# A change to a kernel

A Trainium2 kernel in raw Bass. Each change is traced through the code before it is run; then its result is given, and at the end why.

## The inputs

The reference program's inputs, by name, type and shape:

~~~text
x: float32 [4, 512, 256]
ctx_1024: float32 [4, 64, 256]
L0_attn_q_weight: float32 [256, 16, 16]
L0_attn_v_weight: float32 [256, 16, 16]
L0_attn_out_w: float32 [256, 256]
L0_attn_out_b: float32 [256]
L0_xattn_Wq: float32 [256, 1024]
L0_xattn_bq: float32 [1024]
L0_xattn_Wk: float32 [256, 1024]
L0_xattn_bk: float32 [1024]
L0_xattn_Wv: float32 [256, 1024]
L0_xattn_bv: float32 [1024]
L0_xattn_Wo: float32 [1024, 256]
L0_xattn_bo: float32 [256]
L0_ffn_Ws: float32 [256, 8]
L0_ffn_bs: float32 [8]
L0_ffn_W1: float32 [8, 256, 1024]
L0_ffn_b1: float32 [8, 1024]
L0_ffn_W2: float32 [8, 1024, 256]
L0_ffn_b2: float32 [8, 256]
~~~

## The kernel

This version passes the check below. Parts that the changes do not touch are left out, as marked.

~~~python
def build_program(nc, A, out):
    import concourse.bass as bass
    from concourse import mybir
    from concourse.alu_op_type import AluOpType as ALU
    from contextlib import ExitStack
    import numpy as np
    F32, F32R, BF16 = mybir.dt.float32, mybir.dt.float32r, mybir.dt.bfloat16
    I32, U32 = mybir.dt.int32, mybir.dt.uint32
    ACT = mybir.ActivationFunctionType
    AX = mybir.AxisListType
    P = 128
    T, B, D = A["x"].shape
    ROWS = T * B
    NT = ROWS // P
    NJ = B // P
    MC = D // P
    HS = A["L0_attn_q_weight"].shape[1]
    HD = D // HS
    CB, CK, _ = A["ctx_1024"].shape
    HX = 16
    DK = A["L0_xattn_Wq"].shape[1] // HX
    HK = HX * CK
    NC = HX * DK // P
    E = A["L0_ffn_Ws"].shape[1]
    CAP = ROWS // E
    F = A["L0_ffn_W1"].shape[2]
    FC = F // P
    NH = CAP // P
    PAIRS = [(0, 1), (0, 2), (0, 3), (2, 3), (1, 3), (1, 2)]
    NP = len(PAIRS)
    NBITS = 30
    SEARCHES = NBITS // 2
    LOW_BITS = 14
    HIGH_ROUNDS = (NBITS - LOW_BITS) // 2
    EPS = 1e-5
    NV = 5
# ... lines 37 to 39 left out
    xn3_dram = nc.dram_tensor("xn3_rows", (ROWS, D), F32, kind="Internal").ap()
    xn3_tiles = xn3_dram.rearrange("(i p) d -> p i d", p=P)
    ctx_rows = A["ctx_1024"].rearrange("b k d -> (b k) d").rearrange("(a p) d -> p a d", p=P)
    chunked = lambda w: w.rearrange("(c p) n -> p c n", p=P)
    wq_s = chunked(A["L0_attn_q_weight"].rearrange("m h d -> m (h d)"))
    wv_s = chunked(A["L0_attn_v_weight"].rearrange("m h d -> m (h d)"))
    ow_s = chunked(A["L0_attn_out_w"])
    class At:
        def __init__(self, i, o, size):
            self.i, self.o, self.size = i, o, size
            self.n = i * size + o
        def __add__(self, k):
            return At(self.i, self.o + k, self.size)
        def within(self, count):
            return not isinstance(self.n, int) or 0 <= self.n < count
        @property
        def slot(self):
            return self.o % 2
        @property
        def uses(self):
            return self.i * (self.size // 2) + self.o // 2
        @property
        def group(self):
            return self.i + self.o // self.size
    def wait(eng, sem, value):
        if isinstance(value, int) and value <= 0:
            return
        eng.wait_ge(sem, value)
    class Order:
        def __init__(self, eng, sem):
            self.eng, self.sem, self.base, self.k = eng, sem, 0, 0
        def __call__(self, ins):
            self.k += 1
            ins.then_inc(self.sem, 1)
            self.eng.wait_ge(self.sem, self.base + self.k)
        def enter(self, i, links):
            self.before, self.links = self.base + self.k, links
            self.base, self.k = self.before + i * links, 0
        def leave(self, rounds):
            assert self.k == self.links, f"{self.k} links in the loop's body"
            self.base, self.k = self.before + rounds * self.links, 0
    ctx = ExitStack()
    with ctx:
        sem = lambda name: ctx.enter_context(nc.semaphore(name))
        def region(tensors, stack=None):
            got = [(stack or ctx).enter_context(nc.sbuf_tensor(n, s, d)) for n, s, d in tensors]
            return got if len(got) > 1 else got[0]
        def overlay(*sets):
            def size(tensors):
                return sum(int(np.prod(s[1:])) * (2 if d == BF16 else 4) for _, s, d in tensors)
            order = sorted(range(len(sets)), key=lambda k: size(sets[k]))
            got = {}
            for k in order[:-1]:
                with ExitStack() as turn:
                    got[k] = [turn.enter_context(nc.sbuf_tensor(n, s, d)) for n, s, d in sets[k]]
            got[order[-1]] = [ctx.enter_context(nc.sbuf_tensor(n, s, d)) for n, s, d in sets[order[-1]]]
            return [got[k] for k in range(len(sets))]
        ident, mask16 = region([("ident", [P, P], F32), ("mask16", [P, P], F32)])
        blk_ones, blk_tri = region([("blk_ones", [P, P], BF16), ("blk_tri", [P, P], BF16)])
        one_col = region([("one_col", [P, 2], F32)])
        neg_half = region([("neg_half", [P, NT], F32)])
# ... lines 101 to 103 left out
        stats, mv, rstd = region([("stats", [P, NT, 6], F32), ("mv", [P, NT, 2], F32), ("rstd", [P, NT], F32)])
# ... lines 105 to 118 left out
        (X,), (onehot, iota_rep, xg) = overlay(
            [("X", [P, NT, D], F32)],
            [("onehot", [P, 2, P, NT], BF16), ("iota_rep", [P, P, NT], BF16), ("xg", [P, 2, NH, D], F32)])
# ... lines 122 to 124 left out
        (G_hi, G_lo), (W1_hi, W1_lo), (_, W1_raw) = overlay(
            [("G_hi", [P, MC, CB, HK], F32R), ("G_lo", [P, MC, CB, HK], F32R)],
            [("W1_hi", [P, MC, 4, F], F32R), ("W1_lo", [P, MC, 4, F], F32R)],
            [("beside1", [P, MC, 4, F], F32), ("W1_raw", [P, MC, 4, F], F32)])
        (H_hi, H_lo), attn, (W2_hi, W2_lo), (_, W2_raw) = overlay(
            [("H_hi", [P, CB, NC, D], F32R), ("H_lo", [P, CB, NC, D], F32R)],
            [("xn1", [P, T, D], F32), ("xnT", [P, MC, T, P], F32), ("q", [P, 2, T, D], F32),
             ("dif0", [P, NP, D], F32), ("sq", [P, NP, D], F32), ("acc", [P, T, D], F32),
             ("wqa", [P, MC, D], F32), ("wva", [P, MC, D], F32),
             ("owa", [P, MC, D], F32), ("owT", [P, MC, D], F32), ("Nw", [P, MC, D], F32),
             ("MTs", [P, MC, P], F32), ("dist", [P, NP, HS], F32),
             ("Wk", [P, MC, HK], F32), ("ctx_sb", [P, 2, D], F32), ("bias_raw", [3 * NC, P], F32),
             ("b1_raw", [E * FC, P], F32),
             ("outb_bc", [P, D], F32), ("Wq", [P, MC, HK], F32)],
            [("W2_hi", [P, 4, FC, D], F32R), ("W2_lo", [P, 4, FC, D], F32R)],
            [("beside2", [P, 4, FC, D], F32), ("W2_raw", [P, 4, FC, D], F32)])
        (xn1, xnT, q, dif0, sq, acc, wqa, wva, owa, owT, Nw, MTs, dist, Wk, ctx_sb,
         bias_raw, b1_raw, outb_bc, Wq) = attn
        dif = [dif0[:], Wq[:].rearrange("p a n -> p (a n)")[:, 0:NP * D].rearrange("p (a n) -> p a n", a=NP)]
        (WqT, mixT, _, ctxT, Wv, Wo), late, ffn = overlay(
            [("WqT", [P, NC, D], F32), ("mixT", [P, MC, T, P], F32), ("room", [P, 2 * D], F32),
             ("ctxT", [P, MC, CB * CK], F32), ("Wv", [P, MC, HK], F32),
# ... lines 147 to 161 left out
        bank = lambda i: ctx.enter_context(nc.psum_tensor(f"bank{i}", [P, 512], F32))
        banks = [bank(0), bank(1)]
        q_banks = ctx.enter_context(nc.psum_tensor("q_banks", [P, T, D], F32))
# ... lines 165 to 169 left out
        ld_x = [sem(f"ld_x{j}") for j in range(NJ)]
        ld = {n: sem(f"ld_{n}") for n in ("cols", "ctx", "wqa", "attw", "outb", "small", "wq", "wk", "wv")}
        xn3_stored = sem("xn3_stored")
        x2_stored = sem("x2_stored")
        ident_ready, mask_ready, consts_ready, ones_ready = (
            sem(n) for n in ("ident_ready", "mask_ready", "consts_ready", "ones_ready"))
        pool_order, dve_order = sem("pool_order"), sem("dve_order")
        full = [sem(f"full{b}") for b in range(8)]
        cols_ready, ctxT_ready, owT_ready, MT_ready, Nw_ready = (
            sem(n) for n in ("cols_ready", "ctxT_ready", "owT_ready", "MT_ready", "Nw_ready"))
        WqT_ready, bq_placed, kv_ready = (
            sem(n) for n in ("WqT_ready", "bq_placed", "kv_ready"))
# ... lines 182 to 184 left out
        var1_ready, rstd1_ready, xn1_ready, xnT_ready, q_ready = (
            sem(n) for n in ("var1_ready", "rstd1_ready", "xn1_ready", "xnT_ready", "q_ready"))
# ... lines 187 to 191 left out
        turns = [("ctxT", 4, ctxT_ready, 1), ("owT", 5, owT_ready, 1), ("MT", 6, MT_ready, 1)]
# ... lines 193 to 196 left out
        G_BANKS = (5, 5, 5, 2, 5, 2, 5, 2)
        def KV_turns(c):
            return [(f"KV{c}", 4, V_ready, c + 1)]
        def G_turns(c):
            return [(f"G{c}{m}", G_BANKS[c] + m, G_ready, MC * c + m + 1) for m in range(MC)]
        def block_turns(what, j):
            bank, by = {"T": (0, xnT_ready), "M": (0, mixT_ready), "q": (2, dif_ready), "y": (0, x1_ready)}[what]
            return [(f"{what}{j}{m}", bank + m, by, j + 1 if what == "q" else 2 * j + m + 1) for m in range(2)]
        turns += block_turns("T", 1) + [("WqT2", 5, WqT_ready, 3)] + block_turns("q", 1)
        turns += [("WqT3", 6, WqT_ready, 4)] + KV_turns(0)
        turns += block_turns("T", 2) + G_turns(0) + KV_turns(1) + block_turns("q", 2)
        turns += block_turns("M", 0) + G_turns(1) + block_turns("y", 0)
        turns += block_turns("T", 3) + KV_turns(2) + block_turns("q", 3)
        turns += block_turns("M", 1) + G_turns(2) + block_turns("y", 1)
        turns += KV_turns(3) + G_turns(3) + block_turns("M", 2) + KV_turns(4) + block_turns("y", 2)
# ... lines 212 to 214 left out
        H_BANKS = ((4, 7), (5, 0), (1, 4), (7, 5), (4, 5), (7, 4), (5, 7), (4, 5))
# ... lines 216 to 220 left out
        for what, b, by, count in turns:
# ... lines 222 to 227 left out
        def bank_free(what):
            b, _, before = where[what]
            if before:
                nc.tensor.wait_ge(*before)
            return banks[b]
        def bank_full(eng, what):
            b, n, _ = where[what]
            eng.wait_ge(full[b], n + 1)
            return banks[b]
        def filled(mm, what):
            mm.then_inc(full[where[what][0]], 1)
        block = ctx.enter_context(nc.Block())
        v3 = lambda ap, a: ap.rearrange("p (a n) -> p a n", a=a)
        raw = lambda ap: ap.bitcast(F32)
        by_chunk = lambda bank: v3(bank[:], MC * CB)
        def of_head(G, c, h):
            return G[:].rearrange("p m b n -> p (m b) n")[:, :, c * P + h * DK:c * P + (h + 1) * DK]
        def bias_load(eng, k, name):
            eng.dma_start(bias_raw[k * NC:(k + 1) * NC, :], A[name].rearrange("(c p) -> c p", p=P)).then_inc(ld["cols"], 16)
        def row_broadcast(ap, n):
            return ap.rearrange("(a n) -> a n", a=1).to_broadcast([P, n])
        def sp_part1(sp):
            def load_x(j):
                sp.dma_start(X[:, j::NJ, :], x_rows[:, j::NJ, :]).then_inc(ld_x[j], 16)
            load_x(0)
            sp.dma_start(wqa[:], wq_s).then_inc(ld["wqa"], 16)
            sp.dma_start(ctx_sb[:], ctx_rows).then_inc(ld["ctx"], 16)
            sp.dma_start(owa[:], ow_s).then_inc(ld["attw"], 16)
            sp.dma_start(wva[:], wv_s).then_inc(ld["attw"], 16)
            load_x(1)
            load_x(2)
            sp.dma_start(Wq[:], chunked(A["L0_xattn_Wq"])).then_inc(ld["wq"], 16)
            load_x(3)
            sp.dma_start(Wk[:], chunked(A["L0_xattn_Wk"])).then_inc(ld["wk"], 16)
            sp.dma_start(Wv[:], chunked(A["L0_xattn_Wv"])).then_inc(ld["wv"], 16)
            sp.dma_start(Wo[:], chunked(A["L0_xattn_Wo"])).then_inc(xn3_stored, 16)
        def pool_constants(pool, order):
            g = nc.gpsimd
            g.memset(neg_half[:], -0.5)
            g.memset(eps_col[:], EPS)
            g.memset(neg_one[:], -1.0)
            order(g.memset(ident[:], 0.0))
            g.affine_select(out=ident[:], in_=ident[:], compare_op=ALU.not_equal, fill=1.0, base=0,
                            pattern=[[-1, P]], channel_multiplier=1).then_inc(ident_ready, 1)
        def pool_tables(pool, order):
            g = nc.gpsimd
            order(g.memset(mask16[:], 1.0 / HD ** 0.5))
            m16 = mask16[:].rearrange("p (a n) -> p a n", n=HD)
            order(g.affine_select(out=m16, in_=m16, compare_op=ALU.is_ge, fill=0.0, base=0,
                                  pattern=[[-HD, P // HD], [0, HD]], channel_multiplier=1))
            g.affine_select(out=m16, in_=m16, compare_op=ALU.is_ge, fill=0.0, base=HD - 1,
                            pattern=[[HD, P // HD], [0, HD]], channel_multiplier=-1).then_inc(mask_ready, 1)
        def pool_more_tables(pool, order):
            g = nc.gpsimd
# ... lines 282 to 302 left out
            g.memset(turned[:, 4:5], -1.0)
            g.tensor_scalar(blk_half[:], blk_ones[:], 0.5, None, ALU.mult).then_inc(consts_ready, 1)
        def pool_part1(pool, order):
            g = nc.gpsimd
            def inverse_std(tiles, var_ready, n, done):
                pool.wait_ge(var_ready, n)
                order(g.tensor_scalar(rstd[:, tiles], mv[:, tiles, 1], EPS, None, ALU.add))
                k = len(range(*tiles.indices(NT)))
                order(g.tensor_tensor(rstd[:, tiles], rstd[:, tiles], neg_half[:, 0:k], ALU.pow))
                order(g.tensor_tensor(nmean[:, tiles], mv[:, tiles, 0], rstd[:, tiles], ALU.mult))
                g.tensor_scalar(nmean[:, tiles], nmean[:, tiles], -1.0, None, ALU.mult).then_inc(done, 1)
            inverse_std(slice(0, NT, NJ), var1_ready, 1, rstd1_ready)
            pool_tables(pool, order)
            inverse_std(slice(1, NT, NJ), var1_ready, 2, rstd1_ready)
            pool_more_tables(pool, order)
            for j in range(2, NJ):
                inverse_std(slice(j, NT, NJ), var1_ready, j + 1, rstd1_ready)
            pool.wait_ge(ld["outb"], 16)
            for s in range(NJ):
                if s >= 1:
                    pool.wait_ge(scaled, s)
                    g.tensor_tensor(acc[:], acc[:], q[:, (s - 1) % 2], ALU.add).then_inc(mixed, 1)
                pool.wait_ge(xn1_ready, T * (s + 1))
                g.tensor_tensor(X[:, s::NJ, :], X[:, s::NJ, :],
                                outb_bc[:].unsqueeze(1).to_broadcast([P, T, D]), ALU.add).then_inc(xb_ready, 1)
                pool.wait_ge(weighted, s + 1)
                if s >= 1:
                    pool.wait_ge(full[1], where[f"M{s - 1}1"][1] + 1)
                pair_sums(g, dif[s % 2], order).then_inc(summed, 1)
            pool.wait_ge(scaled, NJ)
            g.tensor_tensor(acc[:], acc[:], q[:, (NJ - 1) % 2], ALU.add).then_inc(mixed, 1)
            for j in range(NJ):
                inverse_std(slice(j, NT, NJ), var2_ready, j + 1, rstd2_ready)
        def pair_sums(eng, w, order):
            order(eng.tensor_tensor(acc[:, 0:4:3, :], w[:, 0:3:2, :], w[:, 1:4:2, :], ALU.add))
            order(eng.tensor_tensor(acc[:, 1:3, :], w[:, 5:6, :].to_broadcast([P, 2, D]), w[:, 4:0:-3, :], ALU.add))
            order(eng.tensor_tensor(acc[:, 0:4:3, :], acc[:, 0:4:3, :], w[:, 2:5:2, :], ALU.add))
            return eng.tensor_tensor(acc[:, 1:3, :], acc[:, 1:3, :], w[:, 0:4:3, :], ALU.subtract)
        def act_part1(act):
            a = nc.scalar
            def normalise(j):
                act.wait_ge(rstd1_ready, j + 1)
                if j >= 1:
                    act.wait_ge(full[1], where[f"T{j - 1}1"][1] + 1)
                for t in range(T):
                    i = t * NJ + j
                    a.activation(xn1[:, t], X[:, i], ACT.Identity, bias=nmean[:, i:i + 1],
                                 scale=rstd[:, i:i + 1]).then_inc(xn1_ready, 1)
            def xnT_evac(j):
                for m in range(MC):
                    ps = bank_full(act, f"T{j}{m}")
                    a.activation(xnT[:, m], v3(ps[:], T), ACT.Copy).then_inc(xnT_ready, 1)
            def q_evac(j, *halves):
                if j >= 2:
                    act.wait_ge(mixed, j - 1)
                for m in halves or range(2):
                    ps = bank_full(act, f"q{j}{m}")
                    a.activation(q[:, j % 2, 2 * m:2 * m + 2], v3(ps[:], 2), ACT.Copy).then_inc(q_ready, 1)
            def squares(j):
                act.wait_ge(dif_ready, j + 1)
                if j >= 1:
                    act.wait_ge(dist_ready, j)
                a.activation(sq[:], dif[j % 2], ACT.Square).then_inc(sq_ready, 1)
            def weights_of(j):
                act.wait_ge(dist_ready, j + 1)
                if j >= 1:
                    act.wait_ge(weighted, j)
                    act.wait_ge(scaled, j)
                a.activation(ex[:, NP], dist[:, 0], ACT.Exp, scale=-1.0 / HD ** 0.5)
                a.activation(ex[:, 0:NP], dist[:], ACT.Exp, scale=-1.0 / HD ** 0.5).then_inc(ex_ready, 1)
            def K_evac(c):
                ps = bank_full(act, f"KV{c}")
                if c >= 2:
                    b, n, _ = where[f"G{c - 2}1"]
                    act.wait_ge(full[b], n + 1)
                a.activation(kT[:, c % 2], ps[:, 0:CB * CK], ACT.Identity,
                             bias=bias_cols[:, NC + c:NC + c + 1]).then_inc(kv_ready, 1)
            def V_evac(c):
                ps = bank_full(act, f"KV{c}")
                a.activation(V_T[:, c], v3(ps[:, CB * CK:2 * CB * CK], CB), ACT.Identity,
                             bias=bias_cols[:, 2 * NC + c:2 * NC + c + 1]).then_inc(V_ready, 1)
            def KV_evac(c):
                K_evac(c)
                V_evac(c)
            def mixT_evac(j):
                for m in range(MC):
                    ps = bank_full(act, f"M{j}{m}")
                    a.activation(mixT[:, m], v3(ps[:], T), ACT.Copy).then_inc(mixT_ready, 1)
            def G_evac(c):
                for h in range(2):
                    ps = bank_full(act, f"G{c}{h}")
                    a.activation(of_head(G_hi, c, h), by_chunk(ps), ACT.Copy, scale=DK ** -0.5).then_inc(G_hi_ready, 1)
            act.wait_ge(ident_ready, 1)
            a.activation(warm[:], ident[:, 0:1], ACT.Exp)
            for k, name in enumerate(("L0_xattn_bq", "L0_xattn_bk", "L0_xattn_bv")):
                bias_load(act, k, name)
            act.dma_start(b1_raw[:], A["L0_ffn_b1"].rearrange("e (c p) -> (e c) p", p=P)).then_inc(ld["cols"], 16)
            act.dma_start(outb_bc[:], row_broadcast(A["L0_attn_out_b"], D)).then_inc(ld["outb"], 16)
            normalise(0)
            act.dma_start(bo_bc[:], row_broadcast(A["L0_xattn_bo"], D)).then_inc(ld["small"], 16)
            act.dma_start(bs_bc[:], row_broadcast(A["L0_ffn_bs"], E)).then_inc(ld["small"], 16)
            act.dma_start(ws_sb[:], chunked(A["L0_ffn_Ws"])).then_inc(ld["small"], 16)
            act.wait_ge(ld_x[0], 16)
            ps = bank_full(act, "ctxT")
            a.activation(ctxT[:], v3(ps[:], MC), ACT.Copy).then_inc(ctxT_ready, 1)
            ps = bank_full(act, "owT")
            a.activation(owT[:], v3(ps[:], MC), ACT.Copy).then_inc(owT_ready, 1)
            xnT_evac(0)
            normalise(1)
            q_evac(0)
            ps = bank_full(act, "cols")
            a.activation(bias_cols[:], ps[:, 0:3 * NC], ACT.Copy).then_inc(cols_ready, 1)
            a.activation(b1_cols[:], ps[:, 32:32 + E * FC], ACT.Copy).then_inc(cols_ready, 1)
            ps = bank_full(act, "N")
            a.activation(Nw[:], v3(ps[:], MC), ACT.Copy).then_inc(Nw_ready, 1)
            squares(0)
            xnT_evac(1)
            weights_of(0)
            q_evac(1)
            normalise(2)
            KV_evac(0)
            squares(1)
            xnT_evac(2)
            G_evac(0)
            weights_of(1)
            KV_evac(1)
            q_evac(2)
            mixT_evac(0)
            G_evac(1)
            normalise(3)
            squares(2)
            xnT_evac(3)
            weights_of(2)
            KV_evac(2)
            q_evac(3)
# ... lines 438 to 453 left out
        def dve_part1(dve, order):
            v = nc.vector
            def statistics(j, var_ready):
                for t in range(T):
                    ins = v.bn_stats(stats[:, t * NJ + j, :], X[:, t * NJ + j, :])
                order(ins)
                for t in range(T):
                    ins = v.bn_aggr(mv[:, t * NJ + j, :], stats[:, t * NJ + j, :])
                ins.then_inc(var_ready, 1)
            def low_parts(c):
                for h in range(2):
                    ps = bank_full(dve, f"G{c}{h}")
                    dve.wait_ge(G_hi_ready, 2 * c + h + 1)
                    v.scalar_tensor_tensor(out=of_head(G_lo, c, h), in0=by_chunk(ps), scalar=DK ** -0.5,
                                           in1=raw(of_head(G_hi, c, h)), op0=ALU.mult,
                                           op1=ALU.subtract).then_inc(G_ready, 1)
            def WqT_evac(k):
                ps = v3(bank_full(dve, f"WqT{k}")[:], 2)
                for c in range(2):
                    ins = v.tensor_scalar(WqT[:, 2 * k + c, 0:D - 1], ps[:, c, 0:D - 1], ps[:, c, D - 1:D], None,
                                          ALU.subtract)
                ins.then_inc(WqT_ready, 1)
            def add_residual(j):
                dve.wait_ge(xb_ready, j + 1)
                for m in range(2):
                    ps = bank_full(dve, f"y{j}{m}")
                    rows = X[:, 2 * m * NJ + j:(2 * m + 1) * NJ + j + 1:NJ, :]
                    v.tensor_tensor(rows, v3(ps[:], 2), rows, ALU.add).then_inc(x1_ready, 1)
            def statistics2(j):
                dve.wait_ge(x1_ready, 2 * (j + 1))
                statistics(j, var2_ready)
            def scale(j):
                dve.wait_ge(summed, j + 1)
                v.tensor_tensor(by_head(acc[:]), by_head(acc[:]),
                                rden.rearrange("p a h -> p (a h)").unsqueeze(2).to_broadcast([P, T * HS, HD]),
                                ALU.mult).then_inc(scaled, 1)
            by_head = lambda ap: ap.rearrange("p a (h d) -> p (a h) d", d=HD)
            def differences(s):
                Q, w = q[:, s % 2], dif[s % 2]
                dve.wait_ge(q_ready, 2 * (s + 1))
                if s == 1:
                    bank_full(dve, "WqT3")
                v.tensor_tensor(w[:, 0:3], q_banks[:, 1:4], Q[:, 0:1].to_broadcast([P, 3, D]), ALU.subtract)
                v.tensor_tensor(w[:, 3:5], q_banks[:, 3:4].to_broadcast([P, 2, D]), Q[:, 2:0:-1], ALU.subtract)
                v.tensor_tensor(w[:, 5:6], q_banks[:, 2:3], Q[:, 1:2], ALU.subtract).then_inc(dif_ready, 1)
            def distances(s):
                dve.wait_ge(sq_ready, s + 1)
                if s >= 1:
                    dve.wait_ge(ex_ready, s)
                v.tensor_reduce(dist[:].rearrange("p a h -> p (a h)"),
                                sq[:].rearrange("p a (h d) -> p (a h) d", d=HD), AX.X, ALU.add).then_inc(dist_ready, 1)
            def weigh(s):
                dve.wait_ge(ex_ready, s + 1)
                for t, first, step in ((0, 0, 1), (1, 4, 1), (2, 1, 2), (3, 2, 1)):
                    ins = v.tensor_reduce(den[:, t], ex[:, first:first + 2 * step + 1:step].rearrange("p a h -> p h a"),
                                          AX.X, ALU.add)
                order(ins)
                order(v.tensor_scalar(den, den, 1.0, None, ALU.add))
                order(v.reciprocal(rden, den))
                v.tensor_scalar(rden[:, 2:4], rden[:, 2:4], -1.0, None, ALU.mult)
                w = dif[s % 2]
                v.tensor_tensor(by_head(w), by_head(w),
                                ex[:, 0:NP].rearrange("p a h -> p (a h)").unsqueeze(2).to_broadcast([P, NP * HS, HD]),
                                ALU.mult).then_inc(weighted, 1)
            for j in range(NJ):
                dve.wait_ge(ld_x[j], 16)
                statistics(j, var1_ready)
                if j == 1:
                    dve.wait_ge(mask_ready, 1)
                    ps = bank_full(dve, "MT")
                    v.tensor_tensor(MTs[:], v3(ps[:, 0:MC * P], MC), mask16[:].unsqueeze(1).to_broadcast([P, MC, P]),
                                    ALU.mult).then_inc(MT_ready, 1)
            differences(0)
            dve.wait_ge(cols_ready, 1)
            v.tensor_copy(WqT[:, :, D - 1], bias_cols[:, 0:NC]).then_inc(bq_placed, 1)
            WqT_evac(0)
            distances(0)
            WqT_evac(1)
            weigh(0)
            differences(1)
            WqT_evac(2)
            WqT_evac(3)
            distances(1)
            scale(0)
            low_parts(0)
            weigh(1)
            differences(2)
            add_residual(0)
            distances(2)
            scale(1)
            low_parts(1)
# ... lines 545 to 563 left out
            dve.wait_ge(consts_ready, 1)
            v.memset(masks[:, 0:1], ((1 << NBITS) - 1) ^ ((1 << LOW_BITS) - 1))
            v.memset(masks[:, 1:2], (1 << LOW_BITS) - 1).then_inc(ones_ready, 1)
        def pe_part1(pe):
            t = nc.tensor
            def xn_transpose(j):
                pe.wait_ge(xn1_ready, T * (j + 1))
                for m in range(MC):
                    ps = bank_free(f"T{j}{m}")
                    for r in range(T):
                        mm = t.transpose(ps[:, r * P:(r + 1) * P], xn1[:, r, m * P:(m + 1) * P], ident[:])
                    filled(mm, f"T{j}{m}")
            def q_product(j):
                pe.wait_ge(xnT_ready, MC * (j + 1))
                for m in range(2):
                    ps = bank_free(f"q{j}{m}")
                    for r in (2 * m, 2 * m + 1):
                        for c in range(MC):
                            mm = t.matmul(ps[:, (r % 2) * D:(r % 2 + 1) * D], xnT[:, c, r], wqa[:, c],
                                          start=c == 0, stop=c == MC - 1)
                    filled(mm, f"q{j}{m}")
            def mix_transpose(j):
                pe.wait_ge(mixed, j + 1)
                for m in range(MC):
                    ps = bank_free(f"M{j}{m}")
                    for r in range(T):
                        mm = t.transpose(ps[:, r * P:(r + 1) * P], acc[:, r, m * P:(m + 1) * P], ident[:])
                    filled(mm, f"M{j}{m}")
            def y_product(j):
                pe.wait_ge(mixT_ready, MC * (j + 1))
                for m in range(2):
                    ps = bank_free(f"y{j}{m}")
                    for r in (2 * m, 2 * m + 1):
                        for c in range(MC):
                            mm = t.matmul(ps[:, (r % 2) * D:(r % 2 + 1) * D], mixT[:, c, r], Nw[:, c],
                                          start=c == 0, stop=c == MC - 1)
                    filled(mm, f"y{j}{m}")
            def WqT_transpose(k):
                ps = bank_free(f"WqT{k}")
                for c in (2 * k, 2 * k + 1):
                    for m in range(MC):
                        o = (c % 2) * D + m * P
                        mm = t.transpose(ps[:, o:o + P], Wq[:, m, c * P:(c + 1) * P], ident[:])
                filled(mm, f"WqT{k}")
            def KV_product(c):
                ps = bank_free(f"KV{c}")
                for o, W in ((0, Wk), (CB * CK, Wv)):
                    for m in range(MC):
                        mm = t.matmul(ps[:, o:o + CB * CK], W[:, m, c * P:(c + 1) * P], ctxT[:, m],
                                      start=m == 0, stop=m == MC - 1)
                filled(mm, f"KV{c}")
            def G_product(c):
                pe.wait_ge(WqT_ready, c // 2 + 1)
                pe.wait_ge(kv_ready, c + 1)
                ps = [bank_free(f"G{c}{h}") for h in range(2)]
                for m in range(MC):
                    for h in range(2):
                        rows = slice(h * DK, (h + 1) * DK)
                        mm = t.matmul(ps[h][:, m * CB * CK:(m + 1) * CB * CK], WqT[rows, c, m * P:(m + 1) * P],
                                      kT[rows, c % 2], start=True, stop=True)
                        if m == MC - 1:
                            filled(mm, f"G{c}{h}")
            pe.wait_ge(ident_ready, 1)
            pe.wait_ge(ld["ctx"], 16)
            ps = bank_free("ctxT")
            for m in range(MC):
                for k in range(2):
                    o = m * CB * CK + k * P
                    mm = t.transpose(ps[:, o:o + P], ctx_sb[:, k, m * P:(m + 1) * P], ident[:])
            filled(mm, "ctxT")
            pe.wait_ge(ld["attw"], 32)
            ps = bank_free("owT")
            for m in range(MC):
                for k in range(MC):
                    mm = t.transpose(ps[:, m * D + k * P:m * D + (k + 1) * P], owa[:, k, m * P:(m + 1) * P], ident[:])
            filled(mm, "owT")
            pe.wait_ge(ld["wqa"], 16)
            ps = bank_free("MT")
            for m in range(MC):
                for k in range(MC):
                    s = slice(m * P, (m + 1) * P)
                    mm = t.matmul(ps[:, s], wva[:, k, s], wqa[:, k, s], start=k == 0, stop=k == MC - 1)
            filled(mm, "MT")
            xn_transpose(0)
            q_product(0)
            pe.wait_ge(ld["cols"], 64)
            ps = bank_free("cols")
            t.transpose(ps[:, 0:3 * NC], bias_raw[:], ident[0:3 * NC, 0:3 * NC])
            filled(t.transpose(ps[:, 32:32 + E * FC], b1_raw[:], ident[0:E * FC, 0:E * FC]), "cols")
            pe.wait_ge(ld["wq"], 16)
            WqT_transpose(0)
            WqT_transpose(1)
            pe.wait_ge(MT_ready, 1)
            pe.wait_ge(owT_ready, 1)
            ps = bank_free("N")
            for m in range(MC):
                mm = t.matmul(ps[:, m * D:(m + 1) * D], MTs[:, m], owT[:, m], start=True, stop=True)
            filled(mm, "N")
            xn_transpose(1)
            WqT_transpose(2)
            q_product(1)
            WqT_transpose(3)
            pe.wait_ge(ld["wk"], 16)
            pe.wait_ge(ld["wv"], 16)
            pe.wait_ge(ctxT_ready, 1)
            KV_product(0)
            pe.wait_ge(bq_placed, 1)
            xn_transpose(2)
            G_product(0)
            KV_product(1)
            q_product(2)
            mix_transpose(0)
            G_product(1)
            pe.wait_ge(Nw_ready, 1)
            y_product(0)
            xn_transpose(3)
            KV_product(2)
            q_product(3)
            mix_transpose(1)
# ... lines 683 to 698 left out
        LEAD_T, LEAD, LAG = 3, 2, 1
        steps = lambda a, b: [At(0, k, NJ) for k in range(a, b)]
        DONE = LAG + 1
        STEPS = steps(-LEAD_T, NT + DONE)
        H_STEPS = STEPS[:LEAD_T + 1]
        H_BEFORE, H_BEFORE_ACT, H_BEFORE_EXP = ((0, 1), (2, 3), (4, 5), (6, 7)), ((0, 1), (2, 3), (5,), (7,)), {-2: 4, -1: 6}
        def run_steps(step, H_chunk=None, H_before=H_BEFORE):
            for nth, k in enumerate(STEPS):
                for c in H_before[nth] if H_chunk and k in H_STEPS else ():
                    H_chunk(c)
                step(k)
        def sc(slot):
            return [banks[2 * slot], banks[2 * slot + 1]]
# ... lines 712 to 725 left out
        def act_H(act):
            a = nc.scalar
            def H_chunk(c):
                for m in range(2):
                    ps = bank_full(act, f"H{c}{m}")
                    a.activation(H_hi[:, 2 * m:2 * m + 2, c], v3(ps[:], 2), ACT.Copy).then_inc(H_hi_ready, 1)
            return H_chunk
        def dve_H(dve):
            def H_chunk(c):
                for m in range(2):
                    ps = bank_full(dve, f"H{c}{m}")
                    dve.wait_ge(H_hi_ready, 2 * c + m + 1)
                    nc.vector.tensor_tensor(H_lo[:, 2 * m:2 * m + 2, c], v3(ps[:], 2), raw(H_hi[:, 2 * m:2 * m + 2, c]),
                                            ALU.subtract).then_inc(H_ready, 1)
            return H_chunk
# ... lines 741 to 747 left out
        def product3(out_ps, hi, lo, rhs_hi, rhs_lo, first, last_one):
            t = nc.tensor
            t.matmul(out_ps, hi, rhs_hi, start=first, stop=False)
            t.matmul(out_ps, hi, rhs_lo, start=False, stop=False)
            return t.matmul(out_ps, lo, rhs_hi, start=False, stop=last_one)
# ... lines 753 to 876 left out
        PLACES = 4
# ... lines 878 to 880 left out
        def load_W1(sp, e):
            sp.dma_start(W1_raw[:, :, e % PLACES],
                         A["L0_ffn_W1"][e].rearrange("(c p) f -> p c f", p=P)).then_inc(W1_loaded[e % PLACES], 16)
        def load_W2(sp, e):
            sp.dma_start(W2_raw[:, e % PLACES],
                         A["L0_ffn_W2"][e].rearrange("(c p) d -> p c d", p=P)).then_inc(W2_loaded[e % PLACES], 16)
        def half(nth):
            e, j = nth // 4, nth % 4
            W = slice(j, j + 1) if j < 2 else slice((j - 2) * FC // 2, (j - 1) * FC // 2)
            return e, j, W
        def halves_at(k):
            return (k.n - NJ,) if NJ <= k.n < NT else ()
# ... lines 893 to 903 left out
        def W_low(pool, nth):
            e, j, part = half(nth)
            p = e % PLACES
            W, hi, lo, hi_ready, ready = ((W1_raw, W1_hi, W1_lo, W1_hi_ready, W1_ready) if j < 2 else
                                          (W2_raw, W2_hi, W2_lo, W2_hi_ready, W2_ready))
            at = (slice(None), part, p) if j < 2 else (slice(None), p, part)
            pool.wait_ge(hi_ready, 2 * e + j % 2 + 1)
            nc.gpsimd.tensor_tensor(lo[at], W[at], raw(hi[at]), ALU.subtract).then_inc(ready, 1)
# ... lines 912 to 920 left out
            def PT_low():
                for g in range(2):
                    dve.wait_ge(PT_hi_ready, 2 * cur.n + g + 1)
                    c = slice(4 * g, 4 * g + 4)
                    v.tensor_tensor(PT_lo[:, cur.slot, c], v3(banks[4 + g][:], 4), raw(PT_hi[:, cur.slot, c]),
                                    ALU.subtract).then_inc(PT_ready, 1)
# ... lines 927 to 982 left out
        def pe_part2(pe):
            pe.wait_ge(ones_ready, 1)
            pe.wait_ge(ld["small"], 48)
            run_steps(lambda k: pe_step(pe, k), H_chunk=pe_H(pe))
# ... lines 987 to 999 left out
        def dve_part2(dve, order):
            run_steps(lambda k: dve_step(dve, k, order), H_chunk=dve_H(dve))
        def pool_part2(pool, order):
            pool.wait_ge(ld["small"], 48)
            run_steps(lambda k: pool_step(pool, k, order))
# ... lines 1005 to 1012 left out
        def wait_W1(eng, e):
            if e < PLACES - 1:
                eng.wait_ge(W1_ready, 2 * (e + 1))
            else:
                eng.wait_ge(W1_late, e - PLACES + 2)
        def wait_W2(eng, e):
            if e < PLACES - 1:
                eng.wait_ge(W2_ready, 2 * (e + 1))
            else:
                eng.wait_ge(W2_late, e - PLACES + 2)
# ... lines 1023 to 1096 left out
        def split_vals(a, b, order):
            v = nc.vector
            both = second[:, a:b].unsqueeze(3).to_broadcast([P, b - a, NT, NV])
            order(v.tensor_tensor(vals_h[:, a:b, :, 1], vals[:, a:b], both, ALU.mult))
            v.tensor_tensor(vals_h[:, a:b, :, 0], vals[:, a:b], vals_h[:, a:b, :, 1], ALU.subtract)
# ... lines 1102 to 1162 left out
        EXPERTS = [At(0, e, 2) for e in range(E)]
        LISTS_AHEAD = 4
        FIRST_LISTS = [At(0, e, 2) for e in range(LISTS_AHEAD)]
# ... lines 1166 to 1177 left out
            def list_of(x):
                pe.wait_ge(onehot_ready, x.n + 1)
                wait(pe, gates_ready, x.n)
                for i in range(NT):
                    mm = t.matmul(banks[5][:, 0:NH * NV], onehot[:, x.slot, :, i],
                                  vals_h[:, x.n, i].rearrange("p h v -> p (h v)"), start=i == 0, stop=i == NT - 1)
                mm.then_inc(list_full, 1)
# ... lines 1185 to 1234 left out
            def xgT_high(x):
                e, s = x.n, x.slot
                act.wait_ge(xgT_full, e + 1)
                wait(act, up_full, (FC // 2) * (e - 1))
                a.activation(xgT_hi[:, s], v3(banks[4][:], MC), ACT.Copy).then_inc(xgT_hi_ready, 1)
# ... lines 1240 to 1292 left out
        def dve_part4(dve, order):
# ... lines 1294 to 1306 left out
            LOW_AT = [[(1, 3)], [(2, 3)], [(1, 4), (2, 4)], [(1, 5)], [(2, 5), (1, 6)], [(2, 6), (1, 7)], [(2, 7)], []]
            def W_low_late(layer, e):
                p = e % PLACES
                W, hi, lo, hi_ready, late = ((W1_raw, W1_hi, W1_lo, W1_hi_ready, W1_late) if layer == 1 else
                                             (W2_raw, W2_hi, W2_lo, W2_hi_ready, W2_late))
                dve.wait_ge(hi_ready, 2 * (e + 1))
                at = (slice(None), slice(None), p) if layer == 1 else (slice(None), p)
                v.tensor_tensor(lo[at], W[at], raw(hi[at]), ALU.subtract).then_inc(late, 1)
            def onehot_of(x):
                wait(dve, list_full, x.n - 1)
                v.tensor_tensor(onehot[:, x.slot], posm[:, x.n].unsqueeze(1).to_broadcast([P, P, NT]), iota_rep[:],
                                ALU.is_equal).then_inc(onehot_ready, 1)
            def read_list(x):
                e, s = x.n, x.slot
                dve.wait_ge(list_full, e + 1)
                order(v.tensor_copy(list_sb[:, s], v3(banks[5][:, 0:NH * NV], NH)))
                v.scalar_tensor_tensor(out=idx[:, e], in0=list_sb[:, s, :, 0], scalar=float(P), in1=list_sb[:, s, :, 1],
                                       op0=ALU.mult, op1=ALU.add).then_inc(idx_ready, 1)
                v.tensor_reduce(gates[:, e], list_sb[:, s, :, 2:NV], AX.X, ALU.add).then_inc(gates_ready, 1)
            def xgT_low(x):
                e, s = x.n, x.slot
                dve.wait_ge(xgT_hi_ready, e + 1)
                v.tensor_tensor(xgT_lo[:, s], v3(banks[4][:], MC), raw(xgT_hi[:, s]), ALU.subtract).then_inc(xgT_ready, 1)
# ... lines 1330 to 1367 left out
        def _(sp):
            sp_part1(sp)
            sp_part2(sp)
            sp_part4(sp)
        @block.gpsimd
        def _(pool):
            order = Order(pool, pool_order)
            pool_constants(pool, order)
            pool_part1(pool, order)
            pool_part2(pool, order)
            pool_part3(pool, order)
            pool_part4(pool, order)
        @block.scalar
        def _(act):
            act_part1(act)
            act_part2(act)
            act_part3(act)
            act_part4(act)
        @block.vector
        def _(dve):
            order = Order(dve, dve_order)
            dve_part1(dve, order)
            dve_part2(dve, order)
            dve_part3(dve, order)
            dve_part4(dve, order)
        @block.tensor
        def _(pe):
            pe_part1(pe)
            pe_part2(pe)
            pe_part3(pe)
            pe_part4(pe)
def kernel(**inputs):
# ... lines 1400 to 1405 left out
    for name, a in inputs.items():
        a = np.ascontiguousarray(a)
        arrays[f"in_{name}"] = a
        A[name] = nc.dram_tensor(f"in_{name}", a.shape, mybir.dt.from_np(a.dtype), kind="ExternalInput").ap()
    out = nc.dram_tensor("out_x", inputs["x"].shape, mybir.dt.float32, kind="ExternalOutput").ap()
# ... lines 1411 to 1413 left out
~~~

## The check

Each version is built for the chip and then run in the instruction-level simulator with its race detector on. The run must end, and the outputs must be finite and agree with the reference within bounds. A version can fail by a data race, a semaphore race, a deadlock, NaN or inf, wrong values, a read of memory that it has not written, or a refusal by the build. The simulator fills memory that was never written with NaN and refuses most reads of bytes that still belong to an earlier tile. The race detector takes semaphore waits and drains, with what follows from them, as order. Queue order serves between TensorE's matmuls and transposes, except in the row-tile case below; on another engine it does not order a compute instruction's write after an earlier compute instruction's read, whatever the distance. It also counts as data races, when nothing orders them, two engines on one PSUM bank and 32-partition quadrant, reads included; two matmuls from different row tiles of one tiling mode into one bank and quadrant; and two Pool instructions in which different Q7 cores both read or both write the same 16 partitions, the cores being counted from each operand's start partition. A wait on an engine's compute instruction covers its earlier compute instructions. Most reads of SBUF or PSUM bytes last written under another tensor's name are refused, padding included.

## Change 1, to the kernel above

~~~diff
--- before.py
+++ after.py
@@ -130,17 +130,18 @@
             [("H_hi", [P, CB, NC, D], F32R), ("H_lo", [P, CB, NC, D], F32R)],
             [("xn1", [P, T, D], F32), ("xnT", [P, MC, T, P], F32), ("q", [P, 2, T, D], F32),
              ("dif0", [P, NP, D], F32), ("sq", [P, NP, D], F32), ("acc", [P, T, D], F32),
-             ("wqa", [P, MC, D], F32), ("wva", [P, MC, D], F32),
-             ("owa", [P, MC, D], F32), ("owT", [P, MC, D], F32), ("Nw", [P, MC, D], F32),
+             ("wqa", [P, MC, D], F32), ("dif1", [P, NP, D], F32),
+             ("owT", [P, MC, D], F32), ("Nw", [P, MC, D], F32),
              ("MTs", [P, MC, P], F32), ("dist", [P, NP, HS], F32),
-             ("Wk", [P, MC, HK], F32), ("ctx_sb", [P, 2, D], F32), ("bias_raw", [3 * NC, P], F32),
+             ("Wk", [P, MC, HK], F32), ("bias_raw", [3 * NC, P], F32),
              ("b1_raw", [E * FC, P], F32),
              ("outb_bc", [P, D], F32), ("Wq", [P, MC, HK], F32)],
             [("W2_hi", [P, 4, FC, D], F32R), ("W2_lo", [P, 4, FC, D], F32R)],
             [("beside2", [P, 4, FC, D], F32), ("W2_raw", [P, 4, FC, D], F32)])
-        (xn1, xnT, q, dif0, sq, acc, wqa, wva, owa, owT, Nw, MTs, dist, Wk, ctx_sb,
+        (xn1, xnT, q, dif0, sq, acc, wqa, dif1, owT, Nw, MTs, dist, Wk,
          bias_raw, b1_raw, outb_bc, Wq) = attn
-        dif = [dif0[:], Wq[:].rearrange("p a n -> p (a n)")[:, 0:NP * D].rearrange("p (a n) -> p a n", a=NP)]
+        wva, owa, ctx_sb = (dif1[:, 2 * i:2 * i + 2] for i in range(3))
+        dif = [dif0[:], dif1[:]]
         (WqT, mixT, _, ctxT, Wv, Wo), late, ffn = overlay(
             [("WqT", [P, NC, D], F32), ("mixT", [P, MC, T, P], F32), ("room", [P, 2 * D], F32),
              ("ctxT", [P, MC, CB * CK], F32), ("Wv", [P, MC, HK], F32),
@@ -173,7 +174,7 @@
         x2_stored = sem("x2_stored")
         ident_ready, mask_ready, consts_ready, ones_ready = (
             sem(n) for n in ("ident_ready", "mask_ready", "consts_ready", "ones_ready"))
-        pool_order, dve_order = sem("pool_order"), sem("dve_order")
+        pool_order, dve_order, powers = sem("pool_order"), sem("dve_order"), sem("powers")
         full = [sem(f"full{b}") for b in range(8)]
         cols_ready, ctxT_ready, owT_ready, MT_ready, Nw_ready = (
             sem(n) for n in ("cols_ready", "ctxT_ready", "owT_ready", "MT_ready", "Nw_ready"))
@@ -202,10 +203,9 @@
         def block_turns(what, j):
             bank, by = {"T": (0, xnT_ready), "M": (0, mixT_ready), "q": (2, dif_ready), "y": (0, x1_ready)}[what]
             return [(f"{what}{j}{m}", bank + m, by, j + 1 if what == "q" else 2 * j + m + 1) for m in range(2)]
-        turns += block_turns("T", 1) + [("WqT2", 5, WqT_ready, 3)] + block_turns("q", 1)
-        turns += [("WqT3", 6, WqT_ready, 4)] + KV_turns(0)
-        turns += block_turns("T", 2) + G_turns(0) + KV_turns(1) + block_turns("q", 2)
-        turns += block_turns("M", 0) + G_turns(1) + block_turns("y", 0)
+        turns += block_turns("T", 1) + block_turns("q", 1) + [("WqT2", 5, WqT_ready, 3)] + KV_turns(0)
+        turns += block_turns("T", 2) + [("WqT3", 6, WqT_ready, 4)] + block_turns("q", 2)
+        turns += G_turns(0) + KV_turns(1) + block_turns("M", 0) + block_turns("y", 0) + G_turns(1)
         turns += block_turns("T", 3) + KV_turns(2) + block_turns("q", 3)
         turns += block_turns("M", 1) + G_turns(2) + block_turns("y", 1)
         turns += KV_turns(3) + G_turns(3) + block_turns("M", 2) + KV_turns(4) + block_turns("y", 2)
@@ -251,10 +251,10 @@
                 sp.dma_start(X[:, j::NJ, :], x_rows[:, j::NJ, :]).then_inc(ld_x[j], 16)
             load_x(0)
             sp.dma_start(wqa[:], wq_s).then_inc(ld["wqa"], 16)
-            sp.dma_start(ctx_sb[:], ctx_rows).then_inc(ld["ctx"], 16)
-            sp.dma_start(owa[:], ow_s).then_inc(ld["attw"], 16)
-            sp.dma_start(wva[:], wv_s).then_inc(ld["attw"], 16)
             load_x(1)
+            sp.dma_start(ctx_sb, ctx_rows).then_inc(ld["ctx"], 16)
+            sp.dma_start(owa, ow_s).then_inc(ld["attw"], 16)
+            sp.dma_start(wva, wv_s).then_inc(ld["attw"], 16)
             load_x(2)
             sp.dma_start(Wq[:], chunked(A["L0_xattn_Wq"])).then_inc(ld["wq"], 16)
             load_x(3)
@@ -304,11 +304,15 @@
             g.tensor_scalar(blk_half[:], blk_ones[:], 0.5, None, ALU.mult).then_inc(consts_ready, 1)
         def pool_part1(pool, order):
             g = nc.gpsimd
+            def self_wait(powers, count=[0]):
+                count[0] += 1
+                pool.wait_ge(powers, count[0])
             def inverse_std(tiles, var_ready, n, done):
                 pool.wait_ge(var_ready, n)
                 order(g.tensor_scalar(rstd[:, tiles], mv[:, tiles, 1], EPS, None, ALU.add))
                 k = len(range(*tiles.indices(NT)))
-                order(g.tensor_tensor(rstd[:, tiles], rstd[:, tiles], neg_half[:, 0:k], ALU.pow))
+                g.tensor_tensor(rstd[:, tiles], rstd[:, tiles], neg_half[:, 0:k], ALU.pow).then_inc(powers, 1)
+                self_wait(powers)
                 order(g.tensor_tensor(nmean[:, tiles], mv[:, tiles, 0], rstd[:, tiles], ALU.mult))
                 g.tensor_scalar(nmean[:, tiles], nmean[:, tiles], -1.0, None, ALU.mult).then_inc(done, 1)
             inverse_std(slice(0, NT, NJ), var1_ready, 1, rstd1_ready)
@@ -340,11 +344,11 @@
             return eng.tensor_tensor(acc[:, 1:3, :], acc[:, 1:3, :], w[:, 0:4:3, :], ALU.subtract)
         def act_part1(act):
             a = nc.scalar
-            def normalise(j):
+            def normalise(j, tiles=range(T)):
                 act.wait_ge(rstd1_ready, j + 1)
                 if j >= 1:
                     act.wait_ge(full[1], where[f"T{j - 1}1"][1] + 1)
-                for t in range(T):
+                for t in tiles:
                     i = t * NJ + j
                     a.activation(xn1[:, t], X[:, i], ACT.Identity, bias=nmean[:, i:i + 1],
                                  scale=rstd[:, i:i + 1]).then_inc(xn1_ready, 1)
@@ -398,39 +402,41 @@
                 bias_load(act, k, name)
             act.dma_start(b1_raw[:], A["L0_ffn_b1"].rearrange("e (c p) -> (e c) p", p=P)).then_inc(ld["cols"], 16)
             act.dma_start(outb_bc[:], row_broadcast(A["L0_attn_out_b"], D)).then_inc(ld["outb"], 16)
-            normalise(0)
+            normalise(0, (0,))
             act.dma_start(bo_bc[:], row_broadcast(A["L0_xattn_bo"], D)).then_inc(ld["small"], 16)
             act.dma_start(bs_bc[:], row_broadcast(A["L0_ffn_bs"], E)).then_inc(ld["small"], 16)
             act.dma_start(ws_sb[:], chunked(A["L0_ffn_Ws"])).then_inc(ld["small"], 16)
             act.wait_ge(ld_x[0], 16)
+            xnT_evac(0)
             ps = bank_full(act, "ctxT")
             a.activation(ctxT[:], v3(ps[:], MC), ACT.Copy).then_inc(ctxT_ready, 1)
+            q_evac(0, 0)
+            normalise(1, (0, 1))
+            q_evac(0, 1)
+            normalise(1, (2, 3))
             ps = bank_full(act, "owT")
             a.activation(owT[:], v3(ps[:], MC), ACT.Copy).then_inc(owT_ready, 1)
-            xnT_evac(0)
-            normalise(1)
-            q_evac(0)
             ps = bank_full(act, "cols")
             a.activation(bias_cols[:], ps[:, 0:3 * NC], ACT.Copy).then_inc(cols_ready, 1)
             a.activation(b1_cols[:], ps[:, 32:32 + E * FC], ACT.Copy).then_inc(cols_ready, 1)
-            ps = bank_full(act, "N")
-            a.activation(Nw[:], v3(ps[:], MC), ACT.Copy).then_inc(Nw_ready, 1)
             squares(0)
             xnT_evac(1)
             weights_of(0)
             q_evac(1)
             normalise(2)
+            ps = bank_full(act, "N")
+            a.activation(Nw[:], v3(ps[:], MC), ACT.Copy).then_inc(Nw_ready, 1)
             KV_evac(0)
             squares(1)
             xnT_evac(2)
+            weights_of(1)
             G_evac(0)
-            weights_of(1)
             KV_evac(1)
             q_evac(2)
             mixT_evac(0)
-            G_evac(1)
             normalise(3)
             squares(2)
+            G_evac(1)
             xnT_evac(3)
             weights_of(2)
             KV_evac(2)
@@ -491,8 +497,6 @@
             def differences(s):
                 Q, w = q[:, s % 2], dif[s % 2]
                 dve.wait_ge(q_ready, 2 * (s + 1))
-                if s == 1:
-                    bank_full(dve, "WqT3")
                 v.tensor_tensor(w[:, 0:3], q_banks[:, 1:4], Q[:, 0:1].to_broadcast([P, 3, D]), ALU.subtract)
                 v.tensor_tensor(w[:, 3:5], q_banks[:, 3:4].to_broadcast([P, 2, D]), Q[:, 2:0:-1], ALU.subtract)
                 v.tensor_tensor(w[:, 5:6], q_banks[:, 2:3], Q[:, 1:2], ALU.subtract).then_inc(dif_ready, 1)
@@ -515,29 +519,37 @@
                 v.tensor_tensor(by_head(w), by_head(w),
                                 ex[:, 0:NP].rearrange("p a h -> p (a h)").unsqueeze(2).to_broadcast([P, NP * HS, HD]),
                                 ALU.mult).then_inc(weighted, 1)
-            for j in range(NJ):
+            dve.wait_ge(ld_x[0], 16)
+            statistics(0, var1_ready)
+            dve.wait_ge(powers, 1)
+            for t in range(1, T):
+                i = t * NJ
+                v.tensor_scalar(xn1[:, t], X[:, i], mv[:, i, 0:1], rstd[:, i:i + 1], ALU.subtract,
+                                ALU.mult).then_inc(xn1_ready, 1)
+            for j in (1, 2):
                 dve.wait_ge(ld_x[j], 16)
                 statistics(j, var1_ready)
-                if j == 1:
-                    dve.wait_ge(mask_ready, 1)
-                    ps = bank_full(dve, "MT")
-                    v.tensor_tensor(MTs[:], v3(ps[:, 0:MC * P], MC), mask16[:].unsqueeze(1).to_broadcast([P, MC, P]),
-                                    ALU.mult).then_inc(MT_ready, 1)
             differences(0)
+            dve.wait_ge(ld_x[3], 16)
+            statistics(3, var1_ready)
+            distances(0)
+            dve.wait_ge(mask_ready, 1)
+            ps = bank_full(dve, "MT")
+            v.tensor_tensor(MTs[:], v3(ps[:, 0:MC * P], MC), mask16[:].unsqueeze(1).to_broadcast([P, MC, P]),
+                            ALU.mult).then_inc(MT_ready, 1)
             dve.wait_ge(cols_ready, 1)
             v.tensor_copy(WqT[:, :, D - 1], bias_cols[:, 0:NC]).then_inc(bq_placed, 1)
             WqT_evac(0)
-            distances(0)
-            WqT_evac(1)
             weigh(0)
             differences(1)
+            WqT_evac(1)
             WqT_evac(2)
+            distances(1)
             WqT_evac(3)
-            distances(1)
             scale(0)
-            low_parts(0)
             weigh(1)
             differences(2)
+            low_parts(0)
             add_residual(0)
             distances(2)
             scale(1)
@@ -564,6 +576,7 @@
             dve.wait_ge(consts_ready, 1)
             v.memset(masks[:, 0:1], ((1 << NBITS) - 1) ^ ((1 << LOW_BITS) - 1))
             v.memset(masks[:, 1:2], (1 << LOW_BITS) - 1).then_inc(ones_ready, 1)
+        WARM_UP = 34
         def pe_part1(pe):
             t = nc.tensor
             def xn_transpose(j):
@@ -624,6 +637,9 @@
                         if m == MC - 1:
                             filled(mm, f"G{c}{h}")
             pe.wait_ge(ident_ready, 1)
+            for _ in range(WARM_UP):
+                t.matmul(banks[7][:, 0:P], ident[:], ident[:], start=True, stop=True)
+            xn_transpose(0)
             pe.wait_ge(ld["ctx"], 16)
             ps = bank_free("ctxT")
             for m in range(MC):
@@ -631,27 +647,28 @@
                     o = m * CB * CK + k * P
                     mm = t.transpose(ps[:, o:o + P], ctx_sb[:, k, m * P:(m + 1) * P], ident[:])
             filled(mm, "ctxT")
+            pe.wait_ge(ld["wqa"], 16)
+            q_product(0)
             pe.wait_ge(ld["attw"], 32)
             ps = bank_free("owT")
             for m in range(MC):
                 for k in range(MC):
                     mm = t.transpose(ps[:, m * D + k * P:m * D + (k + 1) * P], owa[:, k, m * P:(m + 1) * P], ident[:])
             filled(mm, "owT")
-            pe.wait_ge(ld["wqa"], 16)
             ps = bank_free("MT")
             for m in range(MC):
                 for k in range(MC):
                     s = slice(m * P, (m + 1) * P)
                     mm = t.matmul(ps[:, s], wva[:, k, s], wqa[:, k, s], start=k == 0, stop=k == MC - 1)
             filled(mm, "MT")
-            xn_transpose(0)
-            q_product(0)
+            xn_transpose(1)
             pe.wait_ge(ld["cols"], 64)
             ps = bank_free("cols")
             t.transpose(ps[:, 0:3 * NC], bias_raw[:], ident[0:3 * NC, 0:3 * NC])
             filled(t.transpose(ps[:, 32:32 + E * FC], b1_raw[:], ident[0:E * FC, 0:E * FC]), "cols")
             pe.wait_ge(ld["wq"], 16)
             WqT_transpose(0)
+            q_product(1)
             WqT_transpose(1)
             pe.wait_ge(MT_ready, 1)
             pe.wait_ge(owT_ready, 1)
@@ -659,23 +676,21 @@
             for m in range(MC):
                 mm = t.matmul(ps[:, m * D:(m + 1) * D], MTs[:, m], owT[:, m], start=True, stop=True)
             filled(mm, "N")
-            xn_transpose(1)
             WqT_transpose(2)
-            q_product(1)
-            WqT_transpose(3)
             pe.wait_ge(ld["wk"], 16)
             pe.wait_ge(ld["wv"], 16)
             pe.wait_ge(ctxT_ready, 1)
             KV_product(0)
+            xn_transpose(2)
+            WqT_transpose(3)
+            q_product(2)
             pe.wait_ge(bq_placed, 1)
-            xn_transpose(2)
             G_product(0)
             KV_product(1)
-            q_product(2)
             mix_transpose(0)
-            G_product(1)
             pe.wait_ge(Nw_ready, 1)
             y_product(0)
+            G_product(1)
             xn_transpose(3)
             KV_product(2)
             q_product(3)
~~~

### Trace

1. Hunks in order.
 - Overlay: `wva`, `owa`, `ctx_sb` become slices 0:2, 2:4, 4:6 of the new `dif1`. `dif[1]` moves from `Wq` to `dif1`.
 - New semaphore `powers`.
 - `turns`: WqT2, WqT3, G0, KV1, G1 are reordered.
 - SP: `load_x(1)` is issued before the ctx, owa and wva loads.
 - Pool: the `pow` increments `powers`, followed by `self_wait`.
 - ACT: `normalise` takes a tile list; evacuations are reordered.
 - DVE: the WqT3 wait leaves `differences`; DVE writes xn1 tiles 1 to 3 of j=0; MT and the evacuations move.
 - PE: 34 warm-up matmuls into bank 7; products are reordered.

2. Sizes. MC=2 and D=256. The three removed tensors hold 3·2·256 = 1536 floats, and `dif1` holds 6·256 = 1536. The set does not grow. The slices are APs and lose their `[:]` in the DMAs; `owa[:, k, ...]` and `wva[:, k, s]` index an AP with the same rank. Reads and writes all carry the name `dif1`, so the name rule closes.

3. Does `differences(1)` overwrite weights still being read? It waits `q_ready` >= 4, which comes from `q_evac(1)`, which waits for q1's fill. PE issues ctxT, owT and MT before `q_product(1)`, and the Trainium skill (TensorE) says matmuls complete in program order. All three readers are done, and each had waited for its DMA (16, or 32 for attw). Closed. The removed `bank_full(dve, "WqT3")` guarded only `Wq`, which DVE no longer writes here.

4. Does `differences(3)` collide with Pool's `pair_sums` of s=1? It waits `q_ready` >= 8; `q_evac(3)` waits `mixed` >= 2, which Pool raises after `pair_sums` for s=1. Closed. Later H_lo writes cover `dif1`; the last PE lines of part 1 are left out, but H chunks run in part 2, over `acc` and `xn1` as well, in an arrangement this diff leaves alone.

5. Pool order. `pow` increments `powers`; `count` goes 1, 2, ... 8 over the four var1 calls and four var2 calls, since one list serves the whole of `pool_part1`. Each nmean product follows its own wait. `order` loses a link, but its base is computed from `k`, and no visible loop contains these calls. Closed.

6. DVE normalise of j=0. It waits `powers` >= 1. Pool's pow followed `var1_ready` >= 1, so `bn_aggr` has completed and mv is visible to DVE; rstd columns 4, 8, 12 come from that pow. The operands are X, mv[:, i, 0:1] and rstd[:, i:i+1], fp32 scalars in SBUF starting at partition 0. (x − mean)·rstd equals ACT's formula. The later rewrite of mv by `statistics2` follows many `order` waits on DVE, and Pool's rewrite of rstd follows `var2_ready`. Closed.

7. Can `xn1_ready` be met by wrong increments? For j=0 there is one from ACT and three from DVE, total 4. The fifth comes from `normalise(1, (0, 1))`, which waits for T01's fill, and PE filled T01 only after >= 4. So 4 always means these four, for PE and for Pool's in-place X update. Values 8, 12, 16 are ACT's alone. The two halves of `normalise(1)` give tiles 0 to 3 exactly once.

8. `q_evac(0, 0)` has halves `(0,)`, a nonempty tuple, so m=0; the second call gives m=1. `differences(0)` waits for 2, so ACT and DVE do not read q banks together. Closed.

9. Bank order. New PE order: T0, ctxT, q0, owT, MT, T1, cols, WqT0, q1, WqT1, N, WqT2, KV0, T2, WqT3, q2, G0, KV1, M0, y0, G1, T3. Bank 0: T0, T1, T2, M0, y0, T3, as in `turns`. Banks 2 and 3: q0, q1, q2, q3. Bank 5 ends WqT2, G0, G1; bank 6 ends WqT3, G0, G1; bank 4: KV0, KV1. These agree. The turns of cols, WqT0, WqT1 and N are left out; their mutual order on PE is unchanged.

10. xnT reuse: `xnT_evac(1)` waits T1, after q0; T2 is after q1; T3 is after q2. Closed. mixT: M1 follows y0. kT slot 0 for c=2 still waits for G01.

11. Deadlock, early part. DVE's MT evacuation now stands behind `distances(0)`, which needs `squares(0)`, which follows ACT's cols evacuation. PE issues cols before its MT_ready wait. A cycle would need cols to occupy bank 6; that line is not printed and cannot be assumed. N waits for MT_ready: DVE reaches it through q0, sq0, dist0. ACT's N evacuation comes after q1 and `normalise(2)`, whose producers precede N on PE. Even if WqT2 must wait for WqT1's or N's evacuation, those need only q1 and earlier.

12. Deadlock, middle. DVE: diff1, WqT1, WqT2, dist1. dist1 needs sq1, behind ACT's KV0 evacuation; PE KV0 follows WqT2, whose evacuation precedes dist1. WqT3 needs T2, fed by `normalise(2)`. scale(0) needs `summed` 1, from Pool after `weighted` 1. `weights_of(1)` needs `scaled` 1 and dist 2: both reachable before G0. diff2 needs `q_evac(2)`, behind G0 and KV1 evacuations; PE G0 needs WqT_ready 3 and 4 for its banks, both raised earlier. G1 needs `low_parts(0)`, after diff2: reachable.

13. Deadlock, end. y0 needs Nw_ready and mixT; `add_residual(0)` then frees banks 0 and 1 for T3. ACT G1 precedes `xnT_evac(3)`, and PE G1 precedes T3. `weights_of(2)` needs `scaled` 2, from `summed` 2, needing `weighted` 2 and M01: all issued. KV2 needs V_ready 2; q3 needs dif_ready 3. No cycle.

14. Warm-up: ident is waited for; fp32 operands, 128 columns, bank 7, which `H_BANKS` shows exists. No one reads it; a later TensorE writer follows in queue order, and the printed bank reads wait, directly or through a chain of waits, for a counted fill. The warm-up adds no increment, so counts hold. The transposes overwrite the columns read.

15. The forecast is a pass. The riskiest new access is DVE's write of `dif1` over the loaded weights, closed by `dve.wait_ge(q_ready, 2 * (s + 1))` behind q1; next is the shared `xn1_ready`, closed by `normalise`'s wait on T01. The remaining doubt is the unseen turns.

Verdict before the run: it passes the check (chance of passing: 87 in 100).

### Result

The version passed the check.

## Why change 1 passed

A near version failed with a data race:

~~~text
RaceCondition: Single-core race (core 0)
WRITE(Wq) without proper synchronization with prior op READ(Wq) which is PE instruction #85, but this WRITE is only synchronized with PE instructions through #84.
Prior Instruction I-2678 :  PE Matmult wait:S[MT_ready]>=1 out=[dt.float32@bank6_set:[[512, 128], [1, 128]]] in=[dt.float32@ident_set:[[128, 128], [1, 128]], dt.float32@Wq_set+256:[[2048, 128], [1, 128]]] start_tensor_calc=True stop_tensor_calc=True is_transpose=True tile_size=(128, 128) tile_position=(0, 0) 
[cut]
~~~

From that version to this one:

~~~diff
--- before.py
+++ after.py
@@ -131,15 +131,16 @@
             [("xn1", [P, T, D], F32), ("xnT", [P, MC, T, P], F32), ("q", [P, 2, T, D], F32),
              ("dif0", [P, NP, D], F32), ("sq", [P, NP, D], F32), ("acc", [P, T, D], F32),
-             ("wqa", [P, MC, D], F32), ("wva", [P, MC, D], F32),
-             ("owa", [P, MC, D], F32), ("owT", [P, MC, D], F32), ("Nw", [P, MC, D], F32),
+             ("wqa", [P, MC, D], F32), ("dif1", [P, NP, D], F32),
+             ("owT", [P, MC, D], F32), ("Nw", [P, MC, D], F32),
              ("MTs", [P, MC, P], F32), ("dist", [P, NP, HS], F32),
-             ("Wk", [P, MC, HK], F32), ("ctx_sb", [P, 2, D], F32), ("bias_raw", [3 * NC, P], F32),
+             ("Wk", [P, MC, HK], F32), ("bias_raw", [3 * NC, P], F32),
              ("b1_raw", [E * FC, P], F32),
              ("outb_bc", [P, D], F32), ("Wq", [P, MC, HK], F32)],
             [("W2_hi", [P, 4, FC, D], F32R), ("W2_lo", [P, 4, FC, D], F32R)],
             [("beside2", [P, 4, FC, D], F32), ("W2_raw", [P, 4, FC, D], F32)])
-        (xn1, xnT, q, dif0, sq, acc, wqa, wva, owa, owT, Nw, MTs, dist, Wk, ctx_sb,
+        (xn1, xnT, q, dif0, sq, acc, wqa, dif1, owT, Nw, MTs, dist, Wk,
          bias_raw, b1_raw, outb_bc, Wq) = attn
-        dif = [dif0[:], Wq[:].rearrange("p a n -> p (a n)")[:, 0:NP * D].rearrange("p (a n) -> p a n", a=NP)]
+        wva, owa, ctx_sb = (dif1[:, 2 * i:2 * i + 2] for i in range(3))
+        dif = [dif0[:], dif1[:]]
         (WqT, mixT, _, ctxT, Wv, Wo), late, ffn = overlay(
             [("WqT", [P, NC, D], F32), ("mixT", [P, MC, T, P], F32), ("room", [P, 2 * D], F32),
@@ -252,7 +253,7 @@
             sp.dma_start(wqa[:], wq_s).then_inc(ld["wqa"], 16)
             load_x(1)
-            sp.dma_start(ctx_sb[:], ctx_rows).then_inc(ld["ctx"], 16)
-            sp.dma_start(owa[:], ow_s).then_inc(ld["attw"], 16)
-            sp.dma_start(wva[:], wv_s).then_inc(ld["attw"], 16)
+            sp.dma_start(ctx_sb, ctx_rows).then_inc(ld["ctx"], 16)
+            sp.dma_start(owa, ow_s).then_inc(ld["attw"], 16)
+            sp.dma_start(wva, wv_s).then_inc(ld["attw"], 16)
             load_x(2)
             sp.dma_start(Wq[:], chunked(A["L0_xattn_Wq"])).then_inc(ld["wq"], 16)
~~~

`differences(1)` is the most exposed write, because this version drops `bank_full(dve, "WqT3")`. It waits only for `dve.wait_ge(q_ready, 2 * (s + 1))`, that is 4, which proves the q1 products done.

In the near version `dif[1]` was a view of `Wq`. The message's read starts at `Wq_set+256`, in bank 6, with `is_transpose=True`. That is c = 2, m = 0, the first transpose of `WqT_transpose(1)`. PE issues it straight after `q_product(1)`, so #85 is one past the covered #84, likely the last q1 matmul. The message prints no id for the write; the DVE subtraction in `differences(1)` is the likely one.

The passing version has `dif = [dif0[:], dif1[:]]` and `wva, owa, ctx_sb = (dif1[:, 2 * i:2 * i + 2] for i in range(3))`. The readers of those bytes are the ctxT and owT transposes and the MT matmuls, all issued before `q_product(1)`. They had waited for their loads at 16 and 32. The deciding rules are the stated check, under which a wait on an engine's compute instruction covers its earlier compute instructions, and the TensorE page's completion of matmuls in program order.

On a chip. No chip run of this version is shown, and a pass in the simulator leaves that open.

The trace in hindsight. The forecast was right. Step 3 decided it: q1's completion covers the three readers of `dif1`.

Step 5, "no visible loop contains these calls", is false: two Python loops hold six of the eight `inverse_std` calls; unrolled, they leave `k` and the count of 8 sound.

Step 11, "those need only q1 and earlier", is false: N's evacuation needs N's own fill, issued after q1, and `rstd1_ready` >= 3 through `normalise(2)`. Both can still come before WqT2.

Steps 9, 11 and part of 14 rested on left-out turns and bank assignments; step 4 on left-out last PE lines. The pass settles these for the simulator. The near message's `MT_ready` wait on WqT1 in bank 6 also speaks against cols lying between MT and WqT1 there.

To carry over. When a wait is removed from a write into reused memory, list every reader and earlier writer of the new host buffer and check that each is a compute instruction issued, on the same engine, before a compute instruction that the remaining wait covers, or is ordered before the write by other waits or drains. Moving a product ahead of a transpose shrinks that cover.
